# A change to a kernel

A Trainium2 kernel in Tile for eight cores. Each change is traced through the code before it is run; then its result is given, and at the end why.

## The reference

~~~python
import numpy as np
import jax
import jax.numpy as jnp
def _softmax(x, axis=-1):
    return jax.nn.softmax(x, axis=axis)
def _gelu(x):
    return jax.nn.gelu(x, approximate=True)
def _silu(x):
    return jax.nn.silu(x)
def _sigmoid(x):
    return jax.nn.sigmoid(x)
def _layernorm(x, axis=-1, eps=1e-05):
    m = jnp.mean(x, axis=axis, keepdims=True)
    v = jnp.var(x, axis=axis, keepdims=True)
    return (x - m) / jnp.sqrt(v + eps)
def _scatter_add(tgt, idx, src, axis=0):
    return tgt.at[idx].add(src)
def _segment_sum(src, seg, n):
    return jax.ops.segment_sum(src, seg, n)
kernel_name = 'mk_prb_d1_jaxref_r2_31404b'
def setup_float32(seed: int=0):
    np.random.seed(seed)
    _w = jnp.asarray
    def _L0_attn_setup():
        import jax, jax.numpy as jnp
        import numpy as np
        D_MODEL = 1024
        NHEAD = 16
        LN_EPS = 1e-05
        key = jax.random.key(0)
        ks = jax.random.split(key, 6)
        scale = 1.0 / np.sqrt(D_MODEL)
        return {'x': jax.random.normal(ks[0], (4, 2048, D_MODEL), dtype=jnp.float32), 'Wq': jax.random.normal(ks[1], (D_MODEL, D_MODEL), dtype=jnp.float32) * scale, 'Wv': jax.random.normal(ks[2], (D_MODEL, D_MODEL), dtype=jnp.float32) * scale, 'Wg': jax.random.normal(ks[3], (D_MODEL, D_MODEL), dtype=jnp.float32) * scale, 'Wo': jax.random.normal(ks[4], (D_MODEL, D_MODEL), dtype=jnp.float32) * scale, 'beta': jnp.full((NHEAD,), -0.2, dtype=jnp.float32), 'ln_g': jnp.ones((D_MODEL,), dtype=jnp.float32), 'ln_b': jnp.zeros((D_MODEL,), dtype=jnp.float32)}
    _L0_attn_in = _L0_attn_setup()
    def _L0_ffn_setup():
        import jax, jax.numpy as jnp
        import numpy as np
        B, S, D = (1, 512, 1024)
        E, K, F = (64, 8, 384)
        C = 128
        def _moe(x, router_w, w1, v1, w2):
            T = x.shape[0]
            logits = x @ router_w.T
            probs = jax.nn.softmax(logits, axis=-1)
            wts, idx = jax.lax.top_k(probs, K)
            wts = wts / jnp.sum(wts, axis=-1, keepdims=True)
            R = T * K
            e_flat = idx.reshape(-1)
            tok = jnp.arange(R) // K
            order = jnp.argsort(e_flat)
            e_s, tok_s = (e_flat[order], tok[order])
            w_s = wts.reshape(-1)[order]
            counts = jnp.bincount(e_flat, length=E)
            starts = jnp.cumsum(counts) - counts
            pos = jnp.arange(R) - starts[e_s]
            valid = pos < C
            pos_c = jnp.minimum(pos, C - 1)
            xg = jnp.zeros((E, C, D), x.dtype).at[e_s, pos_c].add(jnp.where(valid[:, None], x[tok_s], 0.0))
            h = jax.nn.silu(jnp.einsum('ecd,efd->ecf', xg, w1)) * jnp.einsum('ecd,efd->ecf', xg, v1)
            y = jnp.einsum('ecf,efd->ecd', h, w2)
            yr = y[e_s, pos_c] * jnp.where(valid, w_s, 0.0)[:, None]
            return jnp.zeros((T, D), x.dtype).at[tok_s].add(yr)
        key = jax.random.key(0)
        k0, k1, k2, k3, k4 = jax.random.split(key, 5)
        return {'hidden_states': jax.random.normal(k0, (B, S, D), jnp.float32), 'router_w': jax.random.normal(k1, (E, D), jnp.float32) * 0.02, 'w1': jax.random.normal(k2, (E, F, D), jnp.float32) * 0.02, 'v1': jax.random.normal(k3, (E, F, D), jnp.float32) * 0.02, 'w2': jax.random.normal(k4, (E, F, D), jnp.float32) * 0.02}
    _L0_ffn_in = _L0_ffn_setup()
    _d = {'L0_attn_x': _L0_attn_in['x'], 'L0_attn_Wq': _L0_attn_in['Wq'], 'L0_attn_Wv': _L0_attn_in['Wv'], 'L0_attn_Wg': _L0_attn_in['Wg'], 'L0_attn_Wo': _L0_attn_in['Wo'], 'L0_attn_beta': _L0_attn_in['beta'], 'L0_attn_ln_g': _L0_attn_in['ln_g'], 'L0_attn_ln_b': _L0_attn_in['ln_b'], 'L0_ffn_router_w': _L0_ffn_in['router_w'], 'L0_ffn_w1': _L0_ffn_in['w1'], 'L0_ffn_v1': _L0_ffn_in['v1'], 'L0_ffn_w2': _L0_ffn_in['w2']}
    _x0 = _d['L0_attn_x']
    _d['L0_attn_x'] = jax.random.normal(jax.random.fold_in(jax.random.key(0), 1), (4, 1024, 1024), dtype=_x0.dtype)
    del _x0
    return _d
def reference_float32(L0_attn_x, L0_attn_Wq, L0_attn_Wv, L0_attn_Wg, L0_attn_Wo, L0_attn_beta, L0_attn_ln_g, L0_attn_ln_b, L0_ffn_router_w, L0_ffn_w1, L0_ffn_v1, L0_ffn_w2):
    def _L0_attn_ref(x, Wq, Wv, Wg, Wo, beta, ln_g, ln_b):
        import jax, jax.numpy as jnp
        import numpy as np
        D_MODEL = 1024
        NHEAD = 16
        LN_EPS = 1e-05
        B, S, D = x.shape
        H = NHEAD
        Dh = D // H
        q = (x @ Wq).reshape(B, S, H, Dh)
        v = (x @ Wv).reshape(B, S, H, Dh)
        lam = jax.nn.sigmoid(beta)[None, :, None]
        v_t = jnp.moveaxis(v, 1, 0)
        def step(prev, vt):
            new = lam * prev + vt
            return (new, new)
        _, rest = jax.lax.scan(step, v_t[0], v_t[1:])
        states = jnp.concatenate([v_t[:1], rest], axis=0)
        states = jnp.moveaxis(states, 0, 1)
        y = (q * states).reshape(B, S, D)
        mu = jnp.mean(y, axis=-1, keepdims=True)
        var = jnp.var(y, axis=-1, keepdims=True)
        y = (y - mu) * jax.lax.rsqrt(var + LN_EPS) * ln_g + ln_b
        gate = jax.nn.silu(x @ Wg)
        y = y * gate
        return y @ Wo
    def _L0_ffn_ref(hidden_states, router_w, w1, v1, w2):
        import jax, jax.numpy as jnp
        import numpy as np
        B, S, D = (1, 512, 1024)
        E, K, F = (64, 8, 384)
        C = 128
        def _moe(x, router_w, w1, v1, w2):
            T = x.shape[0]
            logits = x @ router_w.T
            probs = jax.nn.softmax(logits, axis=-1)
            wts, idx = jax.lax.top_k(probs, K)
            wts = wts / jnp.sum(wts, axis=-1, keepdims=True)
            R = T * K
            e_flat = idx.reshape(-1)
            tok = jnp.arange(R) // K
            order = jnp.argsort(e_flat)
            e_s, tok_s = (e_flat[order], tok[order])
            w_s = wts.reshape(-1)[order]
            counts = jnp.bincount(e_flat, length=E)
            starts = jnp.cumsum(counts) - counts
            pos = jnp.arange(R) - starts[e_s]
            valid = pos < C
            pos_c = jnp.minimum(pos, C - 1)
            xg = jnp.zeros((E, C, D), x.dtype).at[e_s, pos_c].add(jnp.where(valid[:, None], x[tok_s], 0.0))
            h = jax.nn.silu(jnp.einsum('ecd,efd->ecf', xg, w1)) * jnp.einsum('ecd,efd->ecf', xg, v1)
            y = jnp.einsum('ecf,efd->ecd', h, w2)
            yr = y[e_s, pos_c] * jnp.where(valid, w_s, 0.0)[:, None]
            return jnp.zeros((T, D), x.dtype).at[tok_s].add(yr)
        b, s, d = hidden_states.shape
        x = hidden_states.transpose(1, 0, 2).reshape(s * b, d)
        out = _moe(x, router_w, w1, v1, w2)
        return out.reshape(s, b, d).transpose(1, 0, 2)
    x = L0_attn_x
    xn = _layernorm(x, axis=-1)
    x = x + _L0_attn_ref(xn, L0_attn_Wq, L0_attn_Wv, L0_attn_Wg, L0_attn_Wo, L0_attn_beta, L0_attn_ln_g, L0_attn_ln_b) + _L0_ffn_ref(xn, L0_ffn_router_w, L0_ffn_w1, L0_ffn_v1, L0_ffn_w2)
    return x
_drawn_inputs = setup_float32
def setup_float32(seed=0):
    import zlib
    import numpy as np
    out = dict(_drawn_inputs(seed))
    spreads = {'L0_attn_beta': (-0.20000000298023224, 0.6),
     'L0_attn_ln_g': (1.0, 0.2),
     'L0_attn_ln_b': (0.0, 0.1)}
    factors = {'L0_ffn_router_w': 3.898, 'L0_ffn_w1': 3.554, 'L0_ffn_v1': 3.427, 'L0_ffn_w2': 3.444}
    for name, (base, spread) in spreads.items():
        noise = np.random.default_rng([zlib.crc32(name.encode()), seed]).standard_normal(out[name].shape)
        drawn = base * np.exp(spread * noise) if base else spread * noise
        out[name] = jnp.asarray(drawn.astype(out[name].dtype))
    for name, factor in factors.items():
        out[name] = (out[name] * factor).astype(out[name].dtype)
    return out
def setup_inputs():
    return {k: jnp.asarray(v).astype(jnp.bfloat16) for k, v in setup_float32(0).items()}
def reference(**inputs):
    out = reference_float32(**{k: v.astype(jnp.float32) for k, v in inputs.items()})
    return jax.tree.map(lambda v: v.astype(jnp.bfloat16), out)
~~~

## The kernel

This version passes the check below. Parts that the changes do not touch are left out, as marked.

~~~python
from concourse import mybir
import concourse.bass as bass
from concourse.libnrt import PhysicalAddress, get_dma_mask_from_physical, logical_to_physical_core_id
BF = mybir.dt.bfloat16
F32 = mybir.dt.float32
I32 = mybir.dt.int32
U32 = mybir.dt.uint32
ALU = mybir.AluOpType
ACT = mybir.ActivationFunctionType
AX = mybir.AxisListType
GROUP = [list(range(8))]
D = 1024
NT = 512
NE = 64
EL = 8
F = 384
KB = 1024
SA = 192
SB = 320
CUT = 2 * SA
EARLY = 4 * CUT
def input_shard_spec():
    e = (("core_a", "core_b", "hbm"), None, None)
    return {"L0_ffn_w1": e, "L0_ffn_v1": e, "L0_ffn_w2": e}
def send_to_rank0(tc, cc, sends, sems):
    for arm in tc.SwitchCoreId([mybir.EngineType.Pool]):
        r = arm.logical % 8
        phys = [logical_to_physical_core_id(arm.logical - r + q, arm.node_id_4, trn_type="TRN2") for q in range(8)]
        masks = [get_dma_mask_from_physical(p, phys[0]) for p in phys]
        if r:
            pa = PhysicalAddress.from_phys(phys[0], node_id=arm.node_id_4)
            for sem, (_, parts) in zip(sems, sends):
                for land, src in parts:
                    cc.remote_dma(land[:, r, :], src, remote_sem=sem, pid=pa.pnc, routing_id=pa.rid,
                                  dma_engine_mask=masks[r])
        else:
            cc.wait_entry_barrier(synchronizes=[land for land, _ in sends])
            total = sum(bin(m).count("1") for m in masks[1:])
            for sem, (land, parts) in zip(sems, sends):
                cc.wait_inc(sem, total * len(parts), acquire=[land])
def kernel(tc, ins, outs):
    import contextlib
    nc = tc.nc
    out2d = outs[0].rearrange("b s d -> (b s) d")
    x2d = ins["L0_attn_x"].rearrange("b s d -> (b s) d")
    rw, w1, v1, w2 = (ins["L0_ffn_" + n] for n in ("router_w", "w1", "v1", "w2"))
    ET = mybir.EngineType
    dense = nc.dram_tensor("dense", [EARLY + 128, D], BF)
    sync_dep = mybir.DependencyInfo(mybir.DependencyClass.Sync, mybir.DependencyReason.DATA)
    def after(later, earlier):
        tc.add_manual_dep(later.ins, earlier.ins.name, sync_dep)
    loads = []
    def ld(dst, src, depth=2, transpose=False):
        i = (nc.sync.dma_start_transpose if transpose else nc.sync.dma_start)(dst, src)
        if depth and len(loads) >= depth:
            after(i, loads[-depth])
        loads.append(i)
        return i
    with contextlib.ExitStack() as st:
        big = st.enter_context(tc.sbuf_pool(name="big", bufs=1))
        cst = st.enter_context(tc.sbuf_pool(name="cst", bufs=1))
        tmp = st.enter_context(tc.sbuf_pool(name="tmp", bufs=2))
# ... lines 63 to 65 left out
        def at(kb, shape, dt, name):
            return big.tile(shape, dt, name=name, offset=int(kb * KB))
        def ct(shape, dt, name):
            return cst.tile(shape, dt, name=name)
        def psa():
            return psA.tile([128, 512], F32, name="ps", tag="a")
# ... lines 72 to 74 left out
        xtok = [at(104 + 2 * k, [128, D], BF, f"xtok{k}") for k in range(4)]
# ... lines 76 to 82 left out
        def load_w(n, kb, depth):
            t = at(kb, [128, 8, D], BF, "w" + n)
            i = [ld(t[:, 4 * hf:4 * hf + 4, :],
                    ins["L0_attn_W" + n][hf * 512:(hf + 1) * 512, :].rearrange("(c p) n -> p c n", p=128), depth)
                 for hf in range(2)]
            return t, i
# ... lines 89 to 92 left out
        Wv, _ = load_w("v", 72, 0)
        Wg, _ = load_w("g", 88, 3)
# ... lines 95 to 108 left out
        def zero(z, eng):
            n = zsize[z]
            return eng(zflat[zoff[z]:zoff[z] + n].rearrange("(p a f) -> p a f", p=128, f=1024),
                       zt[:].unsqueeze(1).to_broadcast([128, n // 131072, 1024]))
# ... lines 113 to 115 left out
        ident = ct([128, 128], BF, "ident")
# ... lines 117 to 123 left out
        ip = ct([128, 1], F32, "ip")
        nc.gpsimd.iota(ip[:], pattern=[[0, 1]], base=0, channel_multiplier=1, allow_small_or_imprecise_dtypes=True)
        RH = ct([128, EL, 68], BF, "RH")
# ... lines 127 to 161 left out
        def transpose8(dst, src, copy, pool=None, tag="a"):
            pt = (pool or psA).tile([128, 8, 128], BF, name="pt" + tag, tag=tag)
            for c in range(8):
                nc.tensor.transpose(pt[:, c, :], src[:, c * 128:(c + 1) * 128], ident[:])
            copy(dst, pt[:])
        def raw_t(k):
            transpose8(xT[:, :, k * 128:(k + 1) * 128], xtok[k], nc.scalar.copy, psH, "hv"[k % 2])
        def norm_t(k, copy):
            transpose8(xnT[:, :, k * 128:(k + 1) * 128], xn[:, k, :], copy)
        def stats(k):
            stt = tmp.tile([128, 2, 6], F32, name="stt")
            for hf in range(2):
                nc.vector.bn_stats(stt[:, hf, :], xtok[k][:, hf * 512:(hf + 1) * 512])
            nc.vector.bn_aggr(mv[:, k, :], stt[:].rearrange("p a b -> p (a b)"))
            ve = tmp.tile([128, 1], F32, name="ve")
            nc.vector.tensor_scalar_add(ve[:], mv[:, k, 1:2], 1e-5)
            nc.gpsimd.tensor_tensor(rstd[:, k:k + 1], ve[:], nhalf[:, 0:1], op=ALU.pow)
        def normalise(k):
            nc.vector.tensor_scalar(xn[:, k, :], xtok[k][:], mv[:, k, 0:1], rstd[:, k:k + 1],
                                    op0=ALU.subtract, op1=ALU.mult)
# ... lines 182 to 199 left out
        pt = psA.tile([128, 8, 128], BF, name="pt", tag="a")
# ... lines 201 to 212 left out
        lampow = at(136, [128, 8, SB], BF, "lampow")
# ... lines 214 to 219 left out
        segs = ((0, SA), (SA, NT))
        vps = {}
        def v_mm(c, d0, d1):
            if c not in vps:
                vps[c] = psa()
            for d in range(d0, d1):
                nc.tensor.matmul(vps[c][:], lhsT=Wv[:, d, c * 128:(c + 1) * 128], rhs=xnT[:, d, :],
                                 start=d == 0, stop=d == 7)
        def scan(c):
            for a, z in segs:
                nc.vector.tensor_tensor_scan(y[:, c, a:z], lam[:, c:c + 1].to_broadcast([128, z - a]),
                                             vps[c][:, a:z], 0.0, op0=ALU.mult, op1=ALU.add)
        psr = psH.tile([128, 4, NE], F32, name="psr", tag="h")
        pss_ = psH.tile([128, 512], F32, name="pss_", tag="v")
# ... lines 234 to 256 left out
        for k in range(4):
            nc.vector.scalar_tensor_tensor(lg[:, k, :], srw[:], nm[:, k:k + 1], psr[:, k, :], op0=ALU.mult, op1=ALU.add)
        for k in range(4):
            nc.vector.max(m8[:, k, :], lg[:, k, :])
        nc.vector.scalar_tensor_tensor(bi[:], m8[:, :, 0], -1.0, rstd[:], op0=ALU.mult, op1=ALU.mult)
        for k in range(4):
            nc.scalar.activation(ex[:, k, :], lg[:, k, :], ACT.Exp, bias=bi[:, k:k + 1], scale=rstd[:, k:k + 1])
        for k in range(4):
            nc.vector.match_replace(rep[:, k, :], m8[:, k, :], lg[:, k, :], -3.0e38)
        nc.vector.tensor_tensor(msk[:], rep[:], lg[:], op=ALU.not_equal)
        nc.vector.tensor_tensor(ex[:], ex[:], msk[:], op=ALU.mult)
        nc.vector.tensor_reduce(sm[:], ex[:], axis=AX.X, op=ALU.add)
        nc.vector.reciprocal(sm[:], sm[:])
        for k in range(4):
# ... lines 271 to 274 left out
        Gr = ct([128, 8, 4 * EL], BF, "Gr")
        with tc.collective(replica_groups=GROUP, shared_outs=[Gr[:]], sems=1) as cc:
            n = cc.remote_dma_broadcast_einops(Gr[:], Gs[:].rearrange("p s k e -> p s (k e)"), remote_sem=cc.sems[0],
                                               rearrange="R p S f -> S p R f")
            sent = cc.last_trigger
            cc.wait_inc(cc.sems[0], n, acquire=[Gr[:]])
        nc.scalar.copy(mskb[:, 0, :], msk[:, 0, :])
        nc.scalar.copy(mskb[0:64, 1, :], msk[0:64, 1, :])
        ew = {}
        def load_e(e, transposes=True, rest=True):
            o = (e % 4) * 18
            if rest:
                ew[e, 2] = at(o + 12, [128, 3, D], BF, f"w2s{e}")
                ld(ew[e, 2][:], w2[e].rearrange("(a p) d -> p a d", p=128))
            if transposes:
                for i, (kb, src) in enumerate(((o, w1), (o + 6, v1))):
                    ew[e, i] = at(kb, [128, 8, F], BF, f"w{i}T{e}")
                    ld(ew[e, i][:], src[e], transpose=True)
        for z in range(8):
            zero(z, lambda d, s_: ld(d, s_, 4))
        Wq, _ = load_w("q", 54, 3)
        for z in range(8, 13):
            zero(z, lambda d, s_: ld(d, s_, 4))
        load_e(0, transposes=False)
        load_e(1, transposes=False)
        gate = at(149, [128, 8, NT], BF, "gate")
        def gates(c):
            ps = psa()
            for d in range(8):
                nc.tensor.matmul(ps[:], lhsT=Wg[:, d, c * 128:(c + 1) * 128], rhs=xnT[:, d, :],
                                 start=d == 0, stop=d == 7)
            nc.scalar.activation(gate[:, c, :], ps[:], ACT.Silu)
        for c in range(8):
            scan(c)
# ... lines 309 to 312 left out
        for j in range(8):
            o = [rg[:, h * 4:h * 4 + 4, j, :].rearrange("p k (b e) -> p k b e", b=4) for h in range(2)]
            for h in range(2):
                nc.scalar.activation(o[h], Grv[:, :, h, :, :], ACT.Copy, scale=jm[:, j:j + 1])
        nc.scalar.copy(lampow[:, :, 0:256], lp32[:])
        psG = psH.tile([128, 512], F32, name="psG", tag="h")
        for i, (h, k) in enumerate((h, k) for h in range(2) for k in range(4)):
            o = 120 - (SA // 8 * h if k == 0 else CUT // 8 + SB // 8 * h + 16 * k - 24)
            nc.tensor.matmul(psG[:, :256], lhsT=sel1[h][:] if k == 1 else selw[:, o:o + 128],
                             rhs=rg[:, h * 4 + k, :, :].rearrange("p j f -> p (j f)"), start=i == 0, stop=i == 7)
        ends = ct([128, 80], F32, "ends")
        nc.vector.tensor_copy(ends[:, 0:8], y[:, :, SA - 1])
        nc.vector.tensor_copy(ends[:, 8:16], y[:, :, NT - 1])
        ps = psa()
        for k in range(2):
            nc.tensor.matmul(ps[:, :NE], lhsT=ones[:], rhs=mskb[:, k, :], start=k == 0, stop=k == 1)
        nc.vector.tensor_copy(ends[:, 16:80], ps[:, :NE])
        eall = ct([128, 8, 80], F32, "eall")
        with tc.collective(replica_groups=GROUP, shared_outs=[eall[:]], sems=1) as cc:
            n = cc.remote_dma_broadcast_einops(eall[:], ends[:], remote_sem=cc.sems[0], repeat="R p f -> S p R f")
            cc.wait_inc(cc.sems[0], n, acquire=[eall[:]])
        Gt = at(52, [128, 32, EL], F32, "Gt")
        nc.vector.tensor_copy(Gt[:].rearrange("p j e -> p (j e)"), psG[:, :256])
# ... lines 336 to 340 left out
        nc.vector.tensor_tensor_scan(rel[:].rearrange("p e j -> p (e j)"), rst[:].rearrange("p e j -> p (e j)"),
                                     mk[:].rearrange("p e j -> p (e j)"), 0.0, op0=ALU.mult, op1=ALU.add)
        tot = ct([128, EL], BF, "tot")
        nc.vector.tensor_copy(tot[:], rel[:, :, 31])
        nc.scalar.copy(RH[:, :, 0:32], rel[:])
        gates(0)
        ps = psa()
        nc.tensor.matmul(ps[:, :EL], lhsT=tri[:], rhs=tot[:], start=True, stop=True)
        cpr = ct([128, EL], F32, "cpr")
        nc.vector.tensor_copy(cpr[:], ps[:, :EL])
        cin = ct([128, EL], F32, "cin")
        nc.vector.tensor_tensor(cin[:], cpr[:], tot[:], op=ALU.add)
        nc.vector.tensor_single_scalar(RH[:, :, 64], cpr[:], 200.0, op=ALU.min)
        ohb = at(8, [128, EL, 128], BF, "ohb")
        def onehot(e):
            oh = tmp.tile([128, 128], F32, name="oh")
            nc.vector.tensor_scalar(oh[:], iq[:, :128], cpr[:, e:e + 1], None, op0=ALU.is_ge)
            nc.vector.scalar_tensor_tensor(ohb[:, e, :], iq[:, :128], cin[:, e:e + 1], oh[:], op0=ALU.is_lt,
                                           op1=ALU.mult)
        slots = ct([128, EL, 68], F32, "slots")
        gates(1)
        for e in range(EL):
# ... lines 363 to 365 left out
        for hf in range(2):
            ps = psa()
            for e4 in range(4):
                e = hf * 4 + e4
                nc.tensor.matmul(ps[:, e4 * 68:(e4 + 1) * 68], lhsT=ohb[:, e, :], rhs=RH[:, e, :], start=True, stop=True)
            nc.vector.tensor_copy(slots[:, hf * 4:hf * 4 + 4, :].rearrange("p e f -> p (e f)"), ps[:, :272])
        qr = ct([128, EL], F32, "qr")
        nc.vector.tensor_tensor(qr[:], ip[:].to_broadcast([128, EL]), slots[:, :, 64], op=ALU.subtract)
        le = at(169, [128, EL, 32], F32, "le")
        nc.vector.tensor_tensor(le[:], slots[:, :, 0:32], qr[:].unsqueeze(2).to_broadcast([128, EL, 32]), op=ALU.is_le)
        cnt = ct([128, EL], F32, "cnt")
        nc.vector.tensor_reduce(cnt[:], le[:], axis=AX.X, op=ALU.add)
        ci = ct([128, EL], I32, "ci")
        nc.vector.tensor_copy(ci[:], cnt[:])
        cb = ct([128, EL], I32, "cb")
        nc.vector.tensor_single_scalar(cb[:], ci[:], 3, op=ALU.bitwise_and)
        bfl = ct([128, EL], F32, "bfl")
        nc.vector.tensor_copy(bfl[:], cb[:])
        xr = ct([128, EL], F32, "xr")
        nc.vector.tensor_tensor(xr[:], cnt[:], bfl[:], op=ALU.subtract)
        nc.vector.tensor_single_scalar(xr[:], xr[:], 0.25, op=ALU.mult)
        nc.vector.scalar_tensor_tensor(xr[:], slots[:, :, 65], 8.0, xr[:], op0=ALU.mult, op1=ALU.add)
        nc.vector.scalar_tensor_tensor(xr[:], bfl[:], 1024.0, xr[:], op0=ALU.mult, op1=ALU.add)
        xi = ct([128, EL], U32, "xi")
        nc.vector.tensor_copy(xi[:], xr[:])
        xgr, xgT = {}, {}
        def gather(e):
            xgr[e] = at(112 + 2 * e, [128, D], BF, f"xg{e}")
            nc.gpsimd.indirect_dma_start(out=xgr[e][:], out_offset=None, in_=x2d,
                                         in_offset=bass.IndirectOffsetOnAxis(ap=xi[:, e:e + 1], axis=0))
        rs_ = {}
        def token_stats(e):
            xg = xgr[e]
            st6 = tmp.tile([128, 2, 6], F32, name="st6")
            for hf in range(2):
                nc.vector.bn_stats(st6[:, hf, :], xg[:, hf * 512:(hf + 1) * 512])
            mv2 = tmp.tile([128, 2], F32, name="mv2", bufs=4)
            nc.vector.bn_aggr(mv2[:], st6[:].rearrange("p a b -> p (a b)"))
            ve = tmp.tile([128, 1], F32, name="ve")
            nc.vector.tensor_scalar_add(ve[:], mv2[:, 1:2], 1e-5)
            rs = tmp.tile([128, 1], F32, name="rs", bufs=4)
            nc.gpsimd.tensor_tensor(rs[:], ve[:], nhalf[:, 0:1], op=ALU.pow)
            rs_[e] = (mv2, rs)
        def token_norm(e):
            xg, (mv2, rs) = xgr[e], rs_[e]
            nb = tmp.tile([128, 1], F32, name="nb")
            nc.vector.scalar_tensor_tensor(nb[:], mv2[:, 0:1], -1.0, rs[:], op0=ALU.mult, op1=ALU.mult)
            nc.scalar.activation(xg[:], xg[:], ACT.Identity, bias=nb[:], scale=rs[:])
        def token_t(e):
            xgT[e] = at(157 + 2 * e, [128, 8, 128], BF, f"xgT{e}")
            transpose8(xgT[e][:], xgr[e], nc.scalar.copy)
        bsel = ct([128, 2, 16], F32, "bsel")
        par = nc.gpsimd.snap((pidg // 2) * 2)
        nc.gpsimd.tensor_copy(bsel[:], eall[:, bass.ds(par, 2), 0:16])
        hf_ = ct([128, 1], F32, "hf_")
        nc.gpsimd.tensor_copy(hf_[:], iq[:, bass.ds(pidg % 2, 1)])
        for e in range(EL):
            gather(e)
        S = [bsel[:, 0, 0:8]]
        for g, (cc_, o) in enumerate(((1, 0), (0, 8))):
            t = ct([128, 8], F32, f"S{g}")
            nc.vector.tensor_tensor(t[:], lend[:, g, :], S[-1], op=ALU.mult)
            nc.vector.tensor_tensor(t[:], t[:], bsel[:, cc_, o:o + 8], op=ALU.add)
            S.append(t[:])
        cry = ct([128, 2, 8], F32, "cry")
        nc.vector.tensor_scalar(cry[:, 0, :], S[0], hf_[:], None, op0=ALU.mult)
        dS = ct([128, 8], F32, "dS")
        nc.vector.tensor_tensor(dS[:], S[2], S[1], op=ALU.subtract)
        nc.vector.scalar_tensor_tensor(cry[:, 1, :], dS[:], hf_[:], S[1], op0=ALU.mult, op1=ALU.add)
        def carry(c):
            for g, (a, z) in enumerate(segs):
                nc.vector.scalar_tensor_tensor(y[:, c, a:z], lampow[:, c, 0:z - a], cry[:, g, c:c + 1], y[:, c, a:z],
                                               op0=ALU.mult, op1=ALU.add)
        for c in range(4, 8):
            gates(c)
        for c in range(8):
            carry(c)
        ye, hT = {}, {}
        def hidden(e):
            ph = psH.tile([128, 512], F32, name="ph", tag="h")
            pv = psH.tile([128, 512], F32, name="pv", tag="v")
            for i, pt in enumerate((ph, pv)):
                for a in range(3):
                    for d in range(8):
                        nc.tensor.matmul(pt[:, a * 128:(a + 1) * 128], lhsT=ew[e, i][:, d, a * 128:(a + 1) * 128],
                                         rhs=xgT[e][:, d, :], start=d == 0, stop=d == 7)
            sl = tmp.tile([128, F], BF, name="sl")
            nc.scalar.activation(sl[:], ph[:, :F], ACT.Silu)
            hT[e] = tmp.tile([128, F], BF, name="hT")
            nc.vector.tensor_tensor(hT[e][:], pv[:, :F], sl[:], op=ALU.mult)
        load_e(0, rest=False)
        load_e(1, rest=False)
        load_e(2)
        Wo, _ = load_w("o", 72, 2)
        pss = psH.tile([128, 512], F32, name="pss", tag="h")
        psq = psH.tile([128, 512], F32, name="psq", tag="v")
        y2s = {}
        acc = [at(173 + 2 * i, [128, NT], F32, f"acc{i}") for i in range(2)]
        accb = [at(177 + i, [128, NT], BF, f"accb{i}") for i in range(2)]
        def sums(c):
            for i, (t, p) in enumerate(((y[:, c, :], pss), (y2s[c][:], psq))):
                if c in (1, 2, 3, 4, 5):
                    nc.gpsimd.tensor_tensor(acc[i][:], (y[:, 0, :], y2s[0][:])[i] if c == 1 else acc[i][:], t, op=ALU.add)
                if c == 5:
                    nc.gpsimd.tensor_copy(accb[i][:], acc[i][:])
                if c > 5:
                    nc.tensor.matmul(p[:], lhsT=ones[:], rhs=t, start=c == 6, stop=False)
                if c == 7:
                    nc.tensor.matmul(p[:], lhsT=ones[:], rhs=accb[i][:], start=False, stop=True)
        for c in range(8):
            ps = psa()
            for d in range(8):
                nc.tensor.matmul(ps[:], lhsT=Wq[:, d, c * 128:(c + 1) * 128], rhs=xnT[:, d, :],
                                 start=d == 0, stop=d == 7)
            nc.vector.tensor_tensor(y[:, c, :], ps[:], y[:, c, :], op=ALU.mult)
            y2s[c] = tmp.tile([128, NT], BF, name="y2", tag="t3", bufs=3)
            nc.scalar.activation(y2s[c][:], y[:, c, :], ACT.Square)
            token_stats(c)
            if c >= 2:
                token_norm(c - 2)
            if c >= 1:
                sums(c - 1)
            if 4 <= c:
                token_t(c - 4)
            if c == 3:
                le2 = at(170, [128, EL, 32], F32, "le2")
                qr1 = ct([128, EL], F32, "qr1")
                nc.vector.tensor_scalar_add(qr1[:], qr[:], 1.0)
                nc.vector.tensor_tensor(le2[:], slots[:, :, 0:32], qr1[:].unsqueeze(2).to_broadcast([128, EL, 32]),
                                        op=ALU.is_equal)
                nc.vector.tensor_tensor(le2[:], le2[:], slots[:, :, 32:64], op=ALU.mult)
                wsl = ct([128, EL], F32, "wsl")
                nc.vector.tensor_reduce(wsl[:], le2[:], axis=AX.X, op=ALU.add)
                nc.vector.tensor_tensor(wsl[:], wsl[:], slots[:, :, 66], op=ALU.mult)
                late = ct([128, EL], F32, "late")
                nc.vector.tensor_tensor(late[:], slots[:, :, 66], slots[:, :, 67], op=ALU.mult)
                early = ct([128, EL], F32, "early")
                nc.vector.tensor_tensor(early[:], slots[:, :, 66], late[:], op=ALU.subtract)
                def dest(valid, width, base, spare, name):
                    sp = ct([128, 1], F32, name + "s")
                    nc.vector.tensor_scalar_add(sp[:], ip[:], float(spare))
                    dr = ct([128, EL], F32, name + "f")
                    nc.vector.scalar_tensor_tensor(dr[:], bfl[:], float(width - 1024), xr[:], op0=ALU.mult, op1=ALU.add)
                    nc.vector.tensor_scalar(dr[:], dr[:], sp[:], float(base), op0=ALU.subtract, op1=ALU.subtract)
                    nc.vector.tensor_tensor(dr[:], dr[:], valid[:], op=ALU.mult)
                    nc.vector.tensor_scalar(dr[:], dr[:], sp[:], None, op0=ALU.add)
                    di = ct([128, EL], U32, name)
                    nc.vector.tensor_copy(di[:], dr[:])
                    return di
                di = dest(early, CUT, 0, EARLY, "di")
        sums(7)
        lng = ct([128, 2, 8], F32, "lng")
        nc.vector.tensor_copy(lng[:], lngb[:])
        mean = at(173, [128, NT], F32, "mean")
        nc.vector.tensor_single_scalar(mean[:], pss[:], 1.0 / D, op=ALU.mult)
        meanb = at(138, [128, NT], BF, "meanb")
        nc.scalar.copy(meanb[:], mean[:])
        m2 = at(175, [128, NT], F32, "m2")
        nc.vector.tensor_tensor(m2[:], mean[:], mean[:], op=ALU.mult)
        R = at(136, [128, NT], F32, "R")
        nc.vector.scalar_tensor_tensor(R[:], psq[:], 1.0 / D, m2[:], op0=ALU.mult, op1=ALU.subtract)
        nc.vector.tensor_scalar(R[:], R[:], 0.0, 1e-5, op0=ALU.max, op1=ALU.add)
        nc.scalar.activation(R[:], R[:], ACT.Sqrt)
        hidden(0)
        token_norm(6)
        nc.vector.reciprocal(R[:], R[:])
        token_norm(7)
        def apply_ln(c0):
            t3 = {}
            for c in (c0, c0 + 1):
                t1 = at(139 + c % 2, [128, NT], BF, f"t1{c}")
                nc.vector.tensor_tensor(t1[:], y[:, c, :], meanb[:], op=ALU.subtract)
                nc.vector.tensor_tensor(t1[:], t1[:], R[:], op=ALU.mult)
                t3[c] = tmp.tile([128, NT], BF, name="t3", tag="t3", bufs=3)
                nc.scalar.activation(t3[c][:], t1[:], ACT.Identity, bias=lng[:, 1, c:c + 1], scale=lng[:, 0, c:c + 1])
            for c in (c0, c0 + 1):
                nc.vector.tensor_tensor(y[:, c, :], t3[c][:], gate[:, c, :], op=ALU.mult)
        def output(e):
            ye[e] = at(157 + 2 * e, [128, D], BF, f"ye{e}")
            for n in range(2):
                ps = psa()
                for a in range(3):
                    nc.tensor.matmul(ps[:], lhsT=hT[e][:, a * 128:(a + 1) * 128],
                                     rhs=ew[e, 2][:, a, n * 512:(n + 1) * 512], start=a == 0, stop=a == 2)
                nc.scalar.activation(ye[e][:, n * 512:(n + 1) * 512], ps[:], ACT.Copy, scale=wsl[:, e:e + 1])
            nc.gpsimd.indirect_dma_start(out=dense[:, :],
                                         out_offset=bass.IndirectOffsetOnAxis(ap=di[:, e:e + 1], axis=0),
                                         in_=ye[e][:], in_offset=None, compute_op=ALU.add)
        ot = at(112, [128, 4, D], BF, "ot")
        def project(k, n, stop=True):
            ps = psa()
            for d in range(8):
                nc.tensor.matmul(ps[:], lhsT=y[:, d, k * 128:(k + 1) * 128], rhs=Wo[:, d, n * 512:(n + 1) * 512],
                                 start=d == 0, stop=stop and d == 7)
            return ps
        def add_to(k, n, ps, other, rows=128):
            nc.vector.tensor_tensor(ot[:rows, k, n * 512:(n + 1) * 512], ps[:rows, :],
                                    other[:rows, n * 512:(n + 1) * 512], op=ALU.add)
        def load_t(e):
            o = (e % 4) * 18
            for i, (kb, src) in enumerate(((o, w1), (o + 6, v1))):
                ew[e, i] = at(kb, [128, 8, F], BF, f"w{i}T{e}")
                ld(ew[e, i][:], src[e], transpose=True)
        def load_2(e):
            ew[e, 2] = at((e % 4) * 18 + 12, [128, 3, D], BF, f"w2s{e}")
            ld(ew[e, 2][:], w2[e].rearrange("(a p) d -> p a d", p=128))
        def project_to(k):
            for n in range(2):
                add_to(k, n, project(k, n), xtok[k])
        load_t(3)
        load_2(3)
        for e in range(1, EL):
            hidden(e)
            if e <= 4:
                token_t(e + 3)
            if e == 6:
                la2 = at(88, [128, 8, D], BF, "la2")
                la3 = at(120, [128, 8, D], BF, "la3")
                la1 = at(149, [128, 8, 512], BF, "la1")
                issued0 = ct([128, 2], BF, "issued0")
                for i in range(2):
                    nc.gpsimd.tensor_copy(issued0[:, i:i + 1], ew[7, i][:, 0, 0:1])
                with tc.collective(replica_groups=GROUP, shared_outs=[la2[:], la3[:]], sems=2, stream="to0",
                                   alternate_barrier_sems=True) as cc:
                    send_to_rank0(tc, cc, [(la2[:], [(la2, ot[:, 2, :])]), (la3[:], [(la3, ot[:, 3, :])])],
                                  cc.sems)
            output(e - 1)
            if e + 3 < EL:
                load_t(e + 3)
                for i in {4: (4,), 5: (5,), 7: (6, 7)}.get(e + 3, ()):
                    load_2(i)
            if e <= 2:
                apply_ln(4 * e - 4)
                apply_ln(4 * e - 2)
            if e in (3, 4):
                project_to(e - 1)
        output(7)
        HD = D // 2
        mo = [at(0, [128, 8, HD], BF, "mo0"), at(8, [128, 8, HD], BF, "mo1"), at(18, [64, 8, D], BF, "mo2")]
        with tc.collective(replica_groups=GROUP, shared_outs=[m[:] for m in mo], sems=3) as cc:
            dv = dense[0:EARLY, :].rearrange("(s r) d -> s r d", s=8)
            for i, (a, z, c0, c1) in enumerate(((0, 128, 0, HD), (0, 128, HD, D), (128, SA, 0, D))):
                n = cc.remote_dma_broadcast_einops(mo[i][:], dv[:, a:z, c0:c1], remote_sem=cc.sems[i],
                                                   rearrange="R S p d -> S p R d")
                cc.wait_inc(cc.sems[i], n, acquire=[mo[i][:]])
        writes = []
        def write(dst, src):
            i = nc.sync.dma_start(dst, src, cond=(pid == 0))
            if len(writes) >= 2:
                after(i, writes[-2])
            writes.append(i)
        def write_ranks(row0, rows, la, own, c0=0, c1=D):
            write(out2d[row0:row0 + rows, c0:c1], own)
            o4 = outs[0].rearrange("b s d -> s b d")
            step = SA if row0 < CUT else SB
            write(o4[row0:row0 + rows, 1:, c0:c1], la[:, 2::2, :])
            write(o4[row0 + step:row0 + step + rows, :, c0:c1], la[:, 1::2, :])
        write_ranks(CUT + 64, 128, la2, ot[:, 2, :])
        write_ranks(CUT + 192, 128, la3, ot[:, 3, :])
        project_to(1)
        lb = [at(36, [128, 8, HD], BF, "lb0"), at(44, [128, 8, HD], BF, "lb1"), at(52, [128, 8, HD], BF, "lb2")]
        with tc.collective(replica_groups=GROUP, shared_outs=[la1[:]] + [l[:] for l in lb], sems=4, stream="to0",
                           alternate_barrier_sems=True) as cc:
            def halves(la, p0):
                return [(la[64 * n:64 * n + 64], ot[p0:p0 + 64, 1, HD * n:HD * n + HD]) for n in range(2)]
            send_to_rank0(tc, cc, [(la1[:], halves(la1, 64))], cc.sems[0:1])
            p0s = [project(0, n, stop=False) for n in range(2)]
            for n in range(2):
                for r in range(8):
                    nc.tensor.matmul(p0s[n][:], lhsT=ident[:], rhs=mo[n][:, r, :], start=False, stop=r == 7)
                add_to(0, n, p0s[n], xtok[0])
                send_to_rank0(tc, cc, [(lb[n][:], [(lb[n], ot[:, 0, HD * n:HD * n + HD])])], cc.sems[1 + n:2 + n])
            for n in range(2):
                ps = psa()
                for r in range(8):
                    nc.tensor.matmul(ps[0:64, :], lhsT=ident[0:64, 0:64], rhs=mo[2][:, r, n * 512:(n + 1) * 512],
                                     start=r == 0, stop=r == 7)
                add_to(1, n, ps, ot[:, 1, :], rows=64)
            send_to_rank0(tc, cc, [(lb[2][:], halves(lb[2], 0))], cc.sems[3:4])
        for n in range(2):
            write_ranks(CUT, 64, la1[64 * n:64 * n + 64], ot[64:128, 1, n * HD:n * HD + HD], n * HD, n * HD + HD)
        for n in range(2):
            write_ranks(0, 128, lb[n], ot[:, 0, n * HD:n * HD + HD], n * HD, n * HD + HD)
        for n in range(2):
            write_ranks(128, 64, lb[2][64 * n:64 * n + 64], ot[0:64, 1, n * HD:n * HD + HD], n * HD, n * HD + HD)
~~~

## The check

Each version is built for the chip and then run in the instruction-level simulator with its race detector on. The run must end, and the outputs must be finite and agree with the reference within bounds. A version can fail by a data race, a semaphore race, a deadlock, NaN or inf, wrong values, a read of memory that it has not written, or a refusal by the build. The simulator fills memory that was never written with NaN and refuses most reads of bytes that still belong to an earlier tile. Tile gives a tile its slot at its first write; tiles of one tag take their slots in the order in which the code first writes them, while other ready work may be reordered; a deadlock over slots is found when the kernel is built.

## Change 1, to the kernel above

~~~diff
--- before.py
+++ after.py
@@ -419,8 +419,6 @@
         nc.gpsimd.tensor_copy(bsel[:], eall[:, bass.ds(par, 2), 0:16])
         hf_ = ct([128, 1], F32, "hf_")
         nc.gpsimd.tensor_copy(hf_[:], iq[:, bass.ds(pidg % 2, 1)])
-        for e in range(EL):
-            gather(e)
         S = [bsel[:, 0, 0:8]]
         for g, (cc_, o) in enumerate(((1, 0), (0, 8))):
             t = ct([128, 8], F32, f"S{g}")
@@ -436,10 +434,19 @@
             for g, (a, z) in enumerate(segs):
                 nc.vector.scalar_tensor_tensor(y[:, c, a:z], lampow[:, c, 0:z - a], cry[:, g, c:c + 1], y[:, c, a:z],
                                                op0=ALU.mult, op1=ALU.add)
+        def carry_pool(c):
+            t = tmp.tile([128, NT], BF, name="t3", tag="t3", bufs=3)
+            for g, (a, z) in enumerate(segs):
+                nc.scalar.activation(t[:, a:z], lampow[:, c, 0:z - a], ACT.Copy, scale=cry[:, g, c:c + 1])
+            nc.gpsimd.tensor_tensor(y[:, c, :], y[:, c, :], t[:], op=ALU.add)
         for c in range(4, 8):
             gates(c)
-        for c in range(8):
+        for c in range(5):
             carry(c)
+        for e in range(EL):
+            gather(e)
+        for c in range(5, 8):
+            carry_pool(c)
         ye, hT = {}, {}
         def hidden(e):
             ph = psH.tile([128, 512], F32, name="ph", tag="h")
@@ -487,33 +494,32 @@
                 sums(c - 1)
             if 4 <= c:
                 token_t(c - 4)
-            if c == 3:
-                le2 = at(170, [128, EL, 32], F32, "le2")
-                qr1 = ct([128, EL], F32, "qr1")
-                nc.vector.tensor_scalar_add(qr1[:], qr[:], 1.0)
-                nc.vector.tensor_tensor(le2[:], slots[:, :, 0:32], qr1[:].unsqueeze(2).to_broadcast([128, EL, 32]),
-                                        op=ALU.is_equal)
-                nc.vector.tensor_tensor(le2[:], le2[:], slots[:, :, 32:64], op=ALU.mult)
-                wsl = ct([128, EL], F32, "wsl")
-                nc.vector.tensor_reduce(wsl[:], le2[:], axis=AX.X, op=ALU.add)
-                nc.vector.tensor_tensor(wsl[:], wsl[:], slots[:, :, 66], op=ALU.mult)
-                late = ct([128, EL], F32, "late")
-                nc.vector.tensor_tensor(late[:], slots[:, :, 66], slots[:, :, 67], op=ALU.mult)
-                early = ct([128, EL], F32, "early")
-                nc.vector.tensor_tensor(early[:], slots[:, :, 66], late[:], op=ALU.subtract)
-                def dest(valid, width, base, spare, name):
-                    sp = ct([128, 1], F32, name + "s")
-                    nc.vector.tensor_scalar_add(sp[:], ip[:], float(spare))
-                    dr = ct([128, EL], F32, name + "f")
-                    nc.vector.scalar_tensor_tensor(dr[:], bfl[:], float(width - 1024), xr[:], op0=ALU.mult, op1=ALU.add)
-                    nc.vector.tensor_scalar(dr[:], dr[:], sp[:], float(base), op0=ALU.subtract, op1=ALU.subtract)
-                    nc.vector.tensor_tensor(dr[:], dr[:], valid[:], op=ALU.mult)
-                    nc.vector.tensor_scalar(dr[:], dr[:], sp[:], None, op0=ALU.add)
-                    di = ct([128, EL], U32, name)
-                    nc.vector.tensor_copy(di[:], dr[:])
-                    return di
-                di = dest(early, CUT, 0, EARLY, "di")
         sums(7)
+        le2 = at(170, [128, EL, 32], F32, "le2")
+        qr1 = ct([128, EL], F32, "qr1")
+        nc.vector.tensor_scalar_add(qr1[:], qr[:], 1.0)
+        nc.vector.tensor_tensor(le2[:], slots[:, :, 0:32], qr1[:].unsqueeze(2).to_broadcast([128, EL, 32]),
+                                op=ALU.is_equal)
+        nc.vector.tensor_tensor(le2[:], le2[:], slots[:, :, 32:64], op=ALU.mult)
+        wsl = ct([128, EL], F32, "wsl")
+        nc.vector.tensor_reduce(wsl[:], le2[:], axis=AX.X, op=ALU.add)
+        nc.vector.tensor_tensor(wsl[:], wsl[:], slots[:, :, 66], op=ALU.mult)
+        late = ct([128, EL], F32, "late")
+        nc.vector.tensor_tensor(late[:], slots[:, :, 66], slots[:, :, 67], op=ALU.mult)
+        early = ct([128, EL], F32, "early")
+        nc.vector.tensor_tensor(early[:], slots[:, :, 66], late[:], op=ALU.subtract)
+        def dest(valid, width, base, spare, name):
+            sp = ct([128, 1], F32, name + "s")
+            nc.vector.tensor_scalar_add(sp[:], ip[:], float(spare))
+            dr = ct([128, EL], F32, name + "f")
+            nc.vector.scalar_tensor_tensor(dr[:], bfl[:], float(width - 1024), xr[:], op0=ALU.mult, op1=ALU.add)
+            nc.vector.tensor_scalar(dr[:], dr[:], sp[:], float(base), op0=ALU.subtract, op1=ALU.subtract)
+            nc.vector.tensor_tensor(dr[:], dr[:], valid[:], op=ALU.mult)
+            nc.vector.tensor_scalar(dr[:], dr[:], sp[:], None, op0=ALU.add)
+            di = ct([128, EL], U32, name)
+            nc.vector.tensor_copy(di[:], dr[:])
+            return di
+        di = dest(early, CUT, 0, EARLY, "di")
         lng = ct([128, 2, 8], F32, "lng")
         nc.vector.tensor_copy(lng[:], lngb[:])
         mean = at(173, [128, NT], F32, "mean")
@@ -572,47 +578,73 @@
         def project_to(k):
             for n in range(2):
                 add_to(k, n, project(k, n), xtok[k])
+        la2 = at(88, [128, 8, D], BF, "la2")
+        la3 = at(120, [128, 8, D], BF, "la3")
+        issued0 = ct([128, 2], BF, "issued0")
+        def send_second():
+            for i in range(2):
+                nc.gpsimd.tensor_copy(issued0[:, i:i + 1], ew[7, i][:, 0, 0:1])
+            with tc.collective(replica_groups=GROUP, shared_outs=[la2[:], la3[:]], sems=2, stream="to0",
+                               alternate_barrier_sems=True) as cc:
+                send_to_rank0(tc, cc, [(la2[:], [(la2, ot[:, 2, :])]), (la3[:], [(la3, ot[:, 3, :])])], cc.sems)
         load_t(3)
         load_2(3)
-        for e in range(1, EL):
+        for e in range(1, EL - 1):
             hidden(e)
             if e <= 4:
                 token_t(e + 3)
-            if e == 6:
-                la2 = at(88, [128, 8, D], BF, "la2")
-                la3 = at(120, [128, 8, D], BF, "la3")
-                la1 = at(149, [128, 8, 512], BF, "la1")
-                issued0 = ct([128, 2], BF, "issued0")
-                for i in range(2):
-                    nc.gpsimd.tensor_copy(issued0[:, i:i + 1], ew[7, i][:, 0, 0:1])
-                with tc.collective(replica_groups=GROUP, shared_outs=[la2[:], la3[:]], sems=2, stream="to0",
-                                   alternate_barrier_sems=True) as cc:
-                    send_to_rank0(tc, cc, [(la2[:], [(la2, ot[:, 2, :])]), (la3[:], [(la3, ot[:, 3, :])])],
-                                  cc.sems)
-            output(e - 1)
             if e + 3 < EL:
                 load_t(e + 3)
                 for i in {4: (4,), 5: (5,), 7: (6, 7)}.get(e + 3, ()):
                     load_2(i)
+            if e == 5:
+                send_second()
+            output(e - 1)
             if e <= 2:
                 apply_ln(4 * e - 4)
                 apply_ln(4 * e - 2)
-            if e in (3, 4):
-                project_to(e - 1)
-        output(7)
+            if e == 4:
+                for k in (2, 3):
+                    project_to(k)
+        output(5)
+        add_to(1, 0, project(1, 0), xtok[1])
+        output(6)
         HD = D // 2
-        mo = [at(0, [128, 8, HD], BF, "mo0"), at(8, [128, 8, HD], BF, "mo1"), at(18, [64, 8, D], BF, "mo2")]
-        with tc.collective(replica_groups=GROUP, shared_outs=[m[:] for m in mo], sems=3) as cc:
-            dv = dense[0:EARLY, :].rearrange("(s r) d -> s r d", s=8)
-            for i, (a, z, c0, c1) in enumerate(((0, 128, 0, HD), (0, 128, HD, D), (128, SA, 0, D))):
-                n = cc.remote_dma_broadcast_einops(mo[i][:], dv[:, a:z, c0:c1], remote_sem=cc.sems[i],
-                                                   rearrange="R S p d -> S p R d")
+        la1 = at(149, [128, 8, HD], BF, "la1")
+        mo = [at(8 * i, [128, 8, HD], BF, f"mo{i}") for i in range(3)]
+        lb = [at(24, [128, 8, HD], BF, "lb0"), at(36, [128, 8, HD], BF, "lb1"), at(44, [128, 8, HD], BF, "lb2")]
+        dv = dense[0:EARLY, :].rearrange("(s r) d -> s r d", s=8)
+        def halves(la, p0):
+            return [(la[64 * n:64 * n + 64], ot[p0:p0 + 64, 1, HD * n:HD * n + HD]) for n in range(2)]
+        with tc.collective(replica_groups=GROUP, shared_outs=[t[:] for t in (la1, *mo, *lb)], sems=7) as cc:
+            hidden(7)
+            add_to(1, 1, project(1, 1), xtok[1])
+            output(7)
+            for i in range(3):
+                parts = [(slice(0, 128), 0, HD * i, 0)] if i < 2 else [(slice(64 * n, 64 * n + 64), 128, HD * n, 0) for n in range(2)]
+                n = sum(cc.remote_dma_broadcast_einops(
+                    mo[i][p, :, :], dv[:, r0:r0 + p.stop - p.start, c0:c0 + HD], remote_sem=cc.sems[i],
+                    rearrange="R S p d -> S p R d") for p, r0, c0, _ in parts)
                 cc.wait_inc(cc.sems[i], n, acquire=[mo[i][:]])
+            send_to_rank0(tc, cc, [(la1[:], halves(la1, 64))], cc.sems[3:4])
+            p0s = [project(0, n, stop=False) for n in range(2)]
+            for n in range(2):
+                for r in range(8):
+                    nc.tensor.matmul(p0s[n][:], lhsT=ident[:], rhs=mo[n][:, r, :], start=False, stop=r == 7)
+                add_to(0, n, p0s[n], xtok[0])
+                send_to_rank0(tc, cc, [(lb[n][:], [(lb[n], ot[:, 0, HD * n:HD * n + HD])])], cc.sems[4 + n:5 + n])
+            for n in range(2):
+                ps = psa()
+                for r in range(8):
+                    nc.tensor.matmul(ps[0:64, :], lhsT=ident[64 * n:64 * n + 64, 64 * n:64 * n + 64],
+                                     rhs=mo[2][64 * n:64 * n + 64, r, :], start=r == 0, stop=r == 7)
+                add_to(1, n, ps, ot[:, 1, :], rows=64)
+            send_to_rank0(tc, cc, [(lb[2][:], halves(lb[2], 0))], cc.sems[6:7])
         writes = []
         def write(dst, src):
             i = nc.sync.dma_start(dst, src, cond=(pid == 0))
-            if len(writes) >= 2:
-                after(i, writes[-2])
+            if len(writes) >= 3:
+                after(i, writes[-3])
             writes.append(i)
         def write_ranks(row0, rows, la, own, c0=0, c1=D):
             write(out2d[row0:row0 + rows, c0:c1], own)
@@ -620,28 +652,10 @@
             step = SA if row0 < CUT else SB
             write(o4[row0:row0 + rows, 1:, c0:c1], la[:, 2::2, :])
             write(o4[row0 + step:row0 + step + rows, :, c0:c1], la[:, 1::2, :])
-        write_ranks(CUT + 64, 128, la2, ot[:, 2, :])
-        write_ranks(CUT + 192, 128, la3, ot[:, 3, :])
-        project_to(1)
-        lb = [at(36, [128, 8, HD], BF, "lb0"), at(44, [128, 8, HD], BF, "lb1"), at(52, [128, 8, HD], BF, "lb2")]
-        with tc.collective(replica_groups=GROUP, shared_outs=[la1[:]] + [l[:] for l in lb], sems=4, stream="to0",
-                           alternate_barrier_sems=True) as cc:
-            def halves(la, p0):
-                return [(la[64 * n:64 * n + 64], ot[p0:p0 + 64, 1, HD * n:HD * n + HD]) for n in range(2)]
-            send_to_rank0(tc, cc, [(la1[:], halves(la1, 64))], cc.sems[0:1])
-            p0s = [project(0, n, stop=False) for n in range(2)]
-            for n in range(2):
-                for r in range(8):
-                    nc.tensor.matmul(p0s[n][:], lhsT=ident[:], rhs=mo[n][:, r, :], start=False, stop=r == 7)
-                add_to(0, n, p0s[n], xtok[0])
-                send_to_rank0(tc, cc, [(lb[n][:], [(lb[n], ot[:, 0, HD * n:HD * n + HD])])], cc.sems[1 + n:2 + n])
-            for n in range(2):
-                ps = psa()
-                for r in range(8):
-                    nc.tensor.matmul(ps[0:64, :], lhsT=ident[0:64, 0:64], rhs=mo[2][:, r, n * 512:(n + 1) * 512],
-                                     start=r == 0, stop=r == 7)
-                add_to(1, n, ps, ot[:, 1, :], rows=64)
-            send_to_rank0(tc, cc, [(lb[2][:], halves(lb[2], 0))], cc.sems[3:4])
+        for k, la in ((2, la2), (3, la3)):
+            for c in range(8):
+                row = (c // 2) * 1024 + CUT + (c % 2) * SB + 64 + 128 * (k - 2)
+                write(out2d[row:row + 128, :], la[:, c, :] if c else ot[:, k, :])
         for n in range(2):
             write_ranks(CUT, 64, la1[64 * n:64 * n + 64], ot[64:128, 1, n * HD:n * HD + HD], n * HD, n * HD + HD)
         for n in range(2):
~~~

### Trace

1. Hunks, in order.
 - Gathers leave the place before `S`. They now follow `carry(0..4)`.
 - `carry_pool(c)` for c = 5..7 uses a `tmp` tile of tag `t3`, ACT, then Pool, and writes `y`.
 - The `le2`/`wsl`/`di` block moves from c == 3 to after `sums(7)`.
 - `la2`, `la3` and `issued0` are named earlier. `send_second` runs at e == 5, and loads go before `output(e-1)`. `project_to(2)` and `project_to(3)` run at e == 4, and `project(1, n)` is split.
 - One collective with 7 semaphores covers `la1`, `mo` (0, 8, 16) and `lb` (24, 36, 44). It encloses `hidden(7)` and `output(7)`, and `mo[2]` is now 128 partitions wide.
 - `la2` and `la3` are written out by 16 row writes, with chain depth 3.

2. `carry_pool`. ACT computes `t[:, a:z]` from `lampow[:, c, 0:z - a]` with a [128,1] F32 scale. The segments are 0..192 and 192..512, so all 512 columns of `t` are written. Pool then adds `y[:, c, :]` and `t`, both in SBUF, so Pool never touches PSUM. The result is y + lampow·carry, the same as `carry`, with one more bf16 rounding of the carry term. `cry` is written by both `cry[:, 0, :]` and `cry[:, 1, :]` before. Legal and numerically close.

3. Tag `t3`, 3 buffers. Can a slot cycle form? First writes run t(5), t(6), t(7), y2(0), y2(1), ... y2(0) needs t(5) released by Pool's add for c = 5. That add waits on ACT and, in Pool's queue, on gathers, whose input `xi` is complete earlier. y2(3) needs y2(0), which `sums(1)` last reads at c == 2. y2(4) needs y2(1), also last read in `sums(1)`. y2(7) needs y2(4), read in `sums(4)` at c == 5. Each release precedes its need.

4. Gathers. `xgr[e]` at 112 + 2e covers 112..128. No tile is first written there between the old and new places. The first reader is `token_stats(0)`, after the gathers. `token_stats(7)` reads `xgr[7]` at c == 7. Each read follows its write and carries its dependency.

5. Does R at 136 collide with `lampow` (136..141)? Its last reads are in `carry_pool(7)`, before `R`, `meanb` and `t1`. Closed.

6. The moved `le2` block. `le2` occupies 170..171. `xgT[6]` (169..171) is first written at e == 3 by `token_t(6)`, after the block. `wsl` and `di` are first read in `output(0)` at e == 1. Inputs `slots`, `qr`, `bfl` and `xr` are `ct` tiles with their own names. Closed.

7. Loads ahead of outputs. At e = 1 `load_2(4)` writes 12..18, where `ew[0, 2]` sits, and `output(0)`, later in the code, still reads that tile. Is this a cycle or a read of the wrong tile? A tile's release depends on all its accessors, so the write of `ew[4, 2]` waits for `output(0)`. `output(0)` needs `hT[0]`, `wsl`, `di` and `ew[0, 2]`, and none of these comes from a later load. PE work before it, `hidden(1)` and `token_t(4)`, needs `ew[1, *]` and `xgr[4]`.
 - e = 2: `load_2(5)` waits for `output(1)`. `load_t(5)` is chained behind `load_2(4)` by `after(i, loads[-depth])`.
 - e = 4: `load_t(7)` needs `hidden(3)`, `load_2(6)` needs `output(2)`, and `load_2(7)` needs `output(3)`, later in this trip. Nothing that `output(3)` reads depends on `load_2(7)`. No cycle; only loads wait.

8. `send_second` at e == 5. `ew[7, i]` is created by `load_t(7)` at e == 4, so the name exists and both are written before the `issued0` copies. `ot[:, 2, :]` and `ot[:, 3, :]` come from `project_to` at e == 4, whose `y` was completed by `apply_ln` at e = 1, 2. `la2` (88..104) needs `Wg` done. `la3` (120..136) overlaps `xgr[4..7]`, last read by `token_t(7)` at e == 4. Rank 0's Pool waits here for the seven senders, while `output(4)` is behind it. The senders need their own `project_to`, their `issued0` copies and the entry signal, none of them behind rank 0's `output(4)`, so no rank waits on that scatter. X-bar hazard: the Trainium skill (Debugging Trainium Hangs) warns that transposes in flight with remote writes can hang. Every sender's Pool first reads both `ew[7]` transposes, the last of them, and Tile serializes transposes against remote sends.

9. Last collective, space. Used bytes in KiB: mo 0..8, 8..16, 16..24; lb 24..32, 36..44, 44..52; la1 149..157. `ew[4]` is 0..18, `ew[5]` 18..36, `ew[6]` 36..54, `ew[7]` 54..72. `output(6)`, the last reader of `ew[6]`, precedes the collective; `ew[7]`, read inside by `hidden(7)` and `output(7)`, is outside every landing tile. `la1` covers `gate`, last read by `apply_ln` at e == 2. So readiness does not wait on work inside.

10. Data inside. The scatter of `output(7)` accumulates into `dense`, and the broadcasts read `dv`, a view of `dense`, later in the code. The read-after-write is tracked as for earlier scatters. For i = 2, n = 0, 1 sends rows 128..192, columns HD·n, into partitions 64n..64n+64. Both increment `sems[2]`, and one wait takes the sum, so no partial count is awaited. Semaphores 0..2, 3, 4, 5, 6 are each used by one landing tile; the printed collectives' data semaphores are 1 + 1 + 2 + 7 = 11, as before (1 + 1 + 2 + 3 + 4).

11. Matmul for `mo[2]`. For n = 1, lhsT `ident[64:128, 64:128]` is an identity block, and rhs `mo[2][64:128, r, :]` starts at the same partition 64, a legal row tile. The Trainium skill (PSUM) says different row tiles must not write one bank together; each n takes its own `psa()` tile, whose reuse waits for `add_to`. `add_to(1, n, ..., rows=64)` reads `ot[:64, 1]`, both halves of which come from `project(1, 0)` and `project(1, 1)`. The `la1` send reads rows 64..128 only, so the halves are disjoint.

12. `hT` has 2 buffers: `hidden(7)` needs `hT[5]`'s slot, and `output(5)` runs before it. `p0s` holds two `psa` tiles, as before.

13. Writes. For c, row = (c//2)·1024 + 384 + (c%2)·320 + 64 + 128(k−2). c = 0, k = 2 gives 448, the old `CUT + 64`. c = 7, k = 3 gives 3·1024 + 896, ending at 1024 of batch 3. c = 3 lands in batch 1 at 768, as `la[:, 1::2, :]` did. Shapes are [128, 1024] on both sides. `la2` is awaited through `acquire=[land]`.

14. Mixing broadcasts and `send_to_rank0` in one collective: rank 0 calls `wait_entry_barrier` for its landings after the broadcasts. The previous final collective also called it several times. How the builder counts the default stream's barrier is not printed, so no fault can rest on it.

15. Weighing: the riskiest access is `load_2(e + 3)` written ahead of `output(e-1)` over the same bytes. It closes because the release takes in `rhs=ew[e, 2][:, a, n * 512:(n + 1) * 512]` and nothing there depends on the new load. Next is the mixed collective. No fault was found, so the forecast is a pass.

Verdict before the run: it passes the check (chance of passing: 75 in 100).

### Result

The version gave wrong values.

~~~text
AssertionError: relative error 2.802701e-01 > 2e-2
assert 0.2802701135717453 < 0.02
~~~

## Trying a fix

The message gives a relative error of 0.28 against a bound of 0.02: finite, but wrong. The change ends the loop at `range(1, EL - 1)`, so e runs 1 to 6 and `output(e - 1)` covers experts 0 to 5. The added line `output(5)` after the loop runs expert 5 again. Each `output` ends in a scatter with `compute_op=ALU.add`, so expert 5 enters `dense` twice on every core, hence eight of 64 experts count double. All accesses are ordered, so no race is reported. Each expert must be scattered once. Dropping the added line keeps the loop uniform and leaves `output(6)` and `output(7)` as the single calls for the rest. Recounted, `hidden`, `token_t`, `token_norm`, `sums`, the carries, the loads and the projections each run once per index.

~~~diff
--- before.py
+++ after.py
@@ -607,5 +607,4 @@
                 for k in (2, 3):
                     project_to(k)
-        output(5)
         add_to(1, 0, project(1, 0), xtok[1])
         output(6)
~~~

The calls become 0 to 5 in the loop, then 6, then 7, so `dense` takes each expert once. `hT[5]` is released by the call at e == 6, before `hidden(7)` needs its slot, and `ye[5]` keeps one tile. No space or semaphore count changes. The remaining risk is a second value fault behind this one, in the two-part `mo[2]` broadcast or the mixed collective; both recount correctly, so a pass is likely. Chance of passing: 92 in 100.

The patched version passed the check.

The run confirms that the extra call was the only fault the check could see; the patched version was not run on a chip. The patch cures the fault: expert 5 is still emitted in the trip e == 6, ahead of `project(1, 0)`, and is now emitted only there. Keeping the added line and skipping `output(e - 1)` at e == 6 would serve as well. The two-part `mo[2]` broadcast and the mixed collective passed unchanged.

## Why change 1 failed

The rule is plain arithmetic: an accumulating scatter is not idempotent, so each expert's `output` must occur once, and ordering cannot make up for a second call. Before the change `range(1, EL)` ended with e = 7 and `output(6)`, and the single `output(7)` followed: eight calls for eight experts. A chip would likewise add the contribution twice (not run).

The trace in hindsight. Step 12 passed over the fault. It wrote "`output(5)` runs before it" and used the call only to free the `hT` slot; whether that call was the first was not asked. Step 1 did not list the added `output(5)` line, and step 7 ran trips 1, 2 and 4 of the loop but not the last, e = 6. Listing the calls would have given 0, 1, 2, 3, 4, 5, 5, 6, 7. Step 10 then treated the scatters as sound because they were ordered, without counting them.

Step 8 is false where it has rank 0's Pool wait for the seven senders' data with `output(4)` behind it: `cc.wait_inc` by default executes nothing, and later accesses to the `acquire` buffers wait. The step's conclusion that no rank waits on rank 0's scatter does not depend on it.

To carry over. When a change shortens a loop and unrolls its tail by hand, write out the full list of calls with their indices, the last trip included, and check that each accumulating scatter occurs exactly once.
